# A change to a kernel

A Trainium2 kernel in Tile for eight cores. Each change is traced through the code before it is run; then its result is given, and at the end why.

## The inputs

From the reference program:

~~~python
kernel_name = 'mk_xattn_seq_d1_seqx_r4_cb2151'
~~~

The reference program's inputs, by name, type and shape, before any split over the cores:

~~~text
x: bfloat16 [128, 128, 256]
ctx_1024: bfloat16 [128, 128, 256]
L0_xattn_ln1_g: bfloat16 [256]
L0_xattn_ln1_b: bfloat16 [256]
L0_xattn_ln2_g: bfloat16 [256]
L0_xattn_ln2_b: bfloat16 [256]
L0_xattn_ln3_g: bfloat16 [256]
L0_xattn_ln3_b: bfloat16 [256]
L0_xattn_a1_wq: bfloat16 [256, 256]
L0_xattn_a1_wk: bfloat16 [256, 256]
L0_xattn_a1_wv: bfloat16 [256, 256]
L0_xattn_a1_wo: bfloat16 [256, 256]
L0_xattn_a1_bo: bfloat16 [256]
L0_xattn_a2_wq: bfloat16 [256, 256]
L0_xattn_a2_wk: bfloat16 [256, 256]
L0_xattn_a2_wv: bfloat16 [256, 256]
L0_xattn_a2_wo: bfloat16 [256, 256]
L0_xattn_a2_bo: bfloat16 [256]
L0_xattn_ff_w1: bfloat16 [256, 2048]
L0_xattn_ff_b1: bfloat16 [2048]
L0_xattn_ff_w2: bfloat16 [1024, 256]
L0_xattn_ff_b2: bfloat16 [256]
L0_xattn_d_q1: bfloat16 [1]
L0_xattn_d_k1: bfloat16 [1]
L0_xattn_d_v1: bfloat16 [1]
L0_xattn_d_w1: bfloat16 [1]
L0_xattn_d_q2: bfloat16 [1]
L0_xattn_d_k2: bfloat16 [1]
L0_xattn_d_v2: bfloat16 [1]
L0_xattn_d_w2: bfloat16 [1]
~~~

## The kernel

This version passes the check below. Parts that the changes do not touch are left out, as marked.

~~~python
import numpy as np
import concourse.bass as bass
import concourse.tile as tile
from concourse import mybir
from concourse.masks import make_identity
DT = mybir.dt
A = mybir.AluOpType
AF = mybir.ActivationFunctionType
F32, BF, F16, I8, I16, I32 = DT.float32, DT.bfloat16, DT.float16, DT.int8, DT.int16, DT.int32
NB = 16
NG = 4
D = 256
FF = 1024
KS = 4096.0
EPS = 1e-5
def input_shard_spec():
    return {}
def general_path(nc, tc, fb, ps, x_all, c_all, out, W, vec, bo, dl, rdl, odv, par, epst, ident):
    out_r = out[:, :, :].rearrange("b p d -> (b p) d")
    def ptile(nm, dt=F32, n=512):
        return ps.tile([128, n], dt, name=nm, bufs=2)
    sc, rdw = [], []
    for a in range(2):
        s_ = fb.tile([128, 1], F32, name=f"fs{a}")
        nc.vector.tensor_scalar(out=s_[:], in0=dl[:, 4 * a:4 * a + 1], scalar1=dl[:, 4 * a + 1:4 * a + 2], scalar2=0.25,
                                op0=A.mult, op1=A.mult)
        sc.append(s_)
    vz = fb.tile([128, 8, 48], BF, name="vz")
    nc.vector.memset(vz[:], 0.0)
    with tc.For_i(0, 128, 1) as b:
        rows = bass.ds(b * 128, 128)
        xb = fb.tile([128, D], BF, name="xb")
        nc.sync.dma_start(xb[:], x_all[rows, :])
        cb = fb.tile([128, D], BF, name="cb")
        nc.sync.dma_start(cb[:], c_all[rows, :])
        xf = fb.tile([128, D], F32, name="xf")
        nc.vector.tensor_copy(xf[:], xb[:])
        def tr(src, dst, gam=None, bet=None):
            tp = ptile("mm", BF, 1024)
            for k in range(2):
                nc.tensor.transpose(tp[:, k * 128:(k + 1) * 128], src[:, k * 128:(k + 1) * 128], ident[:])
            for k in range(2):
                if gam is None:
                    nc.vector.tensor_copy(dst[:, k, :], tp[:, k * 128:(k + 1) * 128])
                else:
                    nc.vector.tensor_scalar(out=dst[:, k, :], in0=tp[:, k * 128:(k + 1) * 128], scalar1=gam[:, k:k + 1],
                                            scalar2=bet[:, k:k + 1], op0=A.mult, op1=A.add)
        def ln(n, i):
            stt = fb.tile([128, 6], F32, name="fstt")
            nc.vector.bn_stats(out=stt[:], in_=xf[:])
            mv = fb.tile([128, 2], F32, name="fmv")
            nc.vector.bn_aggr(out=mv[:], in_=stt[:])
            lv = fb.tile([128, 1], F32, name="flv")
            nc.scalar.activation(lv[:], mv[:, 1:2], AF.Ln, bias=epst[:])
            rs = fb.tile([128, 1], F32, name="frs")
            nc.scalar.activation(rs[:], lv[:], AF.Exp, scale=-0.5)
            hn = fb.tile([128, D], BF, name="fhn")
            nc.vector.tensor_scalar(out=hn[:], in0=xf[:], scalar1=mv[:, 0:1], scalar2=rs[:], op0=A.subtract, op1=A.mult)
            hT = fb.tile([128, 2, 128], BF, name=f"fhT{n}")
            tr(hn[:], hT, vec[f"ln{n}_g"], vec[f"ln{n}_b"])
            nc.vector.tensor_tensor(out=xf[:], in0=xf[:], in1=bo[i][:], op=A.add)
            return hT
        cT = fb.tile([128, 2, 128], BF, name="fcT")
        tr(cb[:], cT)
        for a in range(2):
            hT = ln(a + 1, a)
            kvT = hT if a == 0 else cT
            def proj(w, src, rd):
                p = ptile("mm")
                for m in range(2):
                    for k in range(2):
                        nc.tensor.matmul(p[:, m * 128:(m + 1) * 128], lhsT=w[:, k, m * 128:(m + 1) * 128], rhs=src[:, k, :],
                                         start=(k == 0), stop=(k == 1))
                q8 = fb.tile([128, 2, 128], I8, name="fq8", bufs=2)
                nc.scalar.activation(q8[:], p[:, 0:256].rearrange("p (m n) -> p m n", m=2), AF.Identity, scale=rd)
                return q8
            q8 = proj(W[f"a{a + 1}_wq"], hT, rdl[:, 4 * a:4 * a + 1])
            qT = fb.tile([128, 2, 128], BF, name="fqT")
            nc.vector.tensor_copy(qT[:], q8[:])
            k8 = proj(W[f"a{a + 1}_wk"], kvT, rdl[:, 4 * a + 1:4 * a + 2])
            kT = []
            for pr in range(2):
                t = fb.tile([128, 2, 128], BF, name=f"fkT{pr}")
                nc.vector.tensor_scalar(out=t[:], in0=k8[:], scalar1=par[:, pr:pr + 1], scalar2=None, op0=A.mult)
                kT.append(t)
            p = ptile("mm")
            for k in range(2):
                nc.tensor.matmul(p[:, 0:256], lhsT=kvT[:, k, :], rhs=W[f"a{a + 1}_wv"][:, k, :], start=(k == 0), stop=(k == 1))
            v8 = fb.tile([128, 256], I8, name="fv8")
            nc.scalar.activation(v8[:], p[:, 0:256], AF.Identity, scale=rdl[:, 4 * a + 2:4 * a + 3])
            nc.vector.tensor_copy(vz[:].rearrange("p q (a c) -> p q a c", a=3)[:, :, 0:3:2, :],
                                  v8[:].rearrange("p (q a c) -> p q a c", a=2, c=16))
            sim = fb.tile([128, 16, 128], F32, name="fsim")
            for gq in range(4):
                S = ps.tile([128, 4, 128], F32, name="s0")
                for hh in range(4):
                    m, pr = hh // 2, hh % 2
                    nc.tensor.matmul(S[:, hh, :], lhsT=qT[32 * gq:32 * gq + 32, m, :], rhs=kT[pr][32 * gq:32 * gq + 32, m, :],
                                     start=True, stop=True)
                nc.vector.tensor_scalar(out=sim[:, 4 * gq:4 * gq + 4, :], in0=S[:], scalar1=sc[a][:], scalar2=None, op0=A.mult)
            red = fb.tile([128, 16], F32, name="fred", bufs=2)
            nc.vector.tensor_reduce(out=red[:], in_=sim[:], axis=mybir.AxisListType.X, op=A.max)
            nc.vector.tensor_tensor(out=sim[:], in0=sim[:], in1=red[:, :, None].to_broadcast([128, 16, 128]), op=A.subtract)
            nc.scalar.activation(sim[:], sim[:], AF.Exp)
            sm = fb.tile([128, 16], F32, name="fsm")
            nc.vector.tensor_reduce(out=sm[:], in_=sim[:], axis=mybir.AxisListType.X, op=A.add)
            ri = fb.tile([128, 16], F32, name="fri")
            nc.vector.reciprocal(ri[:], sm[:])
            nc.vector.tensor_tensor(out=sim[:], in0=sim[:], in1=ri[:, :, None].to_broadcast([128, 16, 128]), op=A.mult)
            pi_ = fb.tile([128, 16, 128], I32, name="fpi")
            nc.vector.tensor_scalar(out=pi_[:], in0=sim[:], scalar1=rdl[:, 4 * a + 3:4 * a + 4], scalar2=None, op0=A.mult)
            pq = fb.tile([128, 16, 128], BF, name="fpq")
            nc.vector.tensor_scalar(out=pq[:], in0=pi_[:], scalar1=0.0, scalar2=255.0, op0=A.max, op1=A.min)
            pp = fb.tile([128, 16, 128], BF, name="fpp")
            for hf in range(2):
                tp = ptile("mm", BF, 1024)
                for h in range(8):
                    nc.tensor.transpose(tp[:, h * 128:(h + 1) * 128], pq[:, hf * 8 + h, :], ident[:])
                nc.vector.tensor_copy(pp[:, hf * 8:hf * 8 + 8, :], tp[:].rearrange("p (h i) -> p h i", h=8))
            o = ps.tile([128, 2, 2, 128], F32, name="acc", bufs=2)
            for m in range(2):
                for pr in range(2):
                    for gq in range(4):
                        nc.tensor.matmul(o[32 * gq:32 * gq + 32, m, 0, :], lhsT=vz[:, m * 4 + gq, pr * 16:pr * 16 + 32],
                                         rhs=pp[:, 4 * gq + m * 2 + pr, :], start=(pr == 0), stop=(pr == 1), tile_position=(0, 32 * gq))
            oT = fb.tile([128, 2, 128], BF, name="foT")
# ... lines 127 to 132 left out
        u = fb.tile([128, 8, 128], BF, name="fu")
        for j in range(8):
# ... lines 135 to 139 left out
            ge = fb.tile([128, 128], BF, name="fge")
# ... lines 141 to 146 left out
        yb = fb.tile([128, D], BF, name="fyb")
        nc.vector.tensor_tensor(out=yb[:], in0=p[:, 0:256], in1=xf[:], op=A.add)
        nc.sync.dma_start(out_r[rows, :], yb[:])
LAT = 0.16
class Buf:
    __slots__ = ("tag", "users", "t")
    def __init__(self, tag):
        self.tag, self.users, self.t = tag, [], None
class Op:
    __slots__ = ("name", "alts", "deps", "prio", "alloc", "uses", "lat", "mode", "gate", "end", "eng", "start", "hook", "seq")
class Plan:
    def __init__(self, bufs):
        self.ops, self.bufs, self.slack = [], bufs, SLACK
        self.prog, self.window, self.stop = 0, WIN, 32
    def op(self, name, alts, deps=(), prio=0.0, alloc=(), uses=(), lat=0.0, mode=None, gate=None, hook=None):
        o = Op()
        o.name, o.alts, o.prio, o.lat, o.mode, o.gate, o.hook = name, alts, prio, lat, mode, gate, hook
        o.deps = [d for d in deps if d is not None]
        o.alloc, o.uses = list(alloc), list(uses)
        o.end = o.eng = o.start = None
        o.seq = len(self.ops)
        for b in o.alloc + o.uses:
            b.users.append(o)
        self.ops.append(o)
        return o
    def run(self):
        free, live = {}, {t: [] for t in self.bufs}
        todo, order, mode = list(self.ops), [], "E"
        while todo:
            cand = {}
            for o in todo:
                if self.prog < self.stop and o.prio > self.prog + self.window:
                    continue
                if any(d.end is None for d in o.deps) or (o.gate is not None and not o.gate()):
                    continue
                t0, ok = 0.0, True
                for b in o.alloc:
                    lv, n = live[b.tag], self.bufs[b.tag]
# ... lines 185 to 218 left out
        return order
def c_act(n, psum=True, ptr=0):
    return ((61 if psum else 112) + n + 112 * ptr) / 1200.0
def c_dve(n, mode=1, psum=False, ptr=0):
    return ((62 if psum else 66) + 58 * ptr + n / mode) / 960.0
def c_pe(cols, tiled=False):
    return cols / 1950.0 + (0.1 if tiled else 0.03)
def kernel(tc, ins, outs):
    nc = tc.nc
    P = "L0_xattn_"
    x_all = ins["x"][:, :, :].rearrange("b p d -> (b p) d")
    c_all = ins["ctx_1024"][:, :, :].rearrange("b p d -> (b p) d")
    out = outs[0]
    out_v = out[:, :, :].rearrange("(r b) p d -> p r b d", r=8)
    from contextlib import ExitStack
    with ExitStack() as st:
        cpool = st.enter_context(tc.tile_pool(name="cst", bufs=1))
        big = st.enter_context(tc.tile_pool(name="big", bufs=1))
        ek0 = st.enter_context(tc.tile_pool(name="ek0", bufs=1))
        wk = st.enter_context(tc.tile_pool(name="wk", bufs=2))
        fk = st.enter_context(tc.tile_pool(name="fk", bufs=2))
        at = st.enter_context(ExitStack())
        ak = at.enter_context(tc.tile_pool(name="ak", bufs=2))
        ps = st.enter_context(tc.tile_pool(name="ps", bufs=1, space=bass.MemoryType.PSUM))
        dr = st.enter_context(tc.tile_pool(name="dr", bufs=4, space=bass.MemoryType.DRAM))
        e0 = st.enter_context(ExitStack())
        BUFS = {"s0": 1, "s1": 1, "mm": 2, "acc": 2, "hn": 2, "hT": 4, "qT": 2, "kT0": 2, "kT1": 2, "cT": 2, "c_sb": 2,
                "q8": 4, "v8": 3, "e": 5, "rb": 4, "ti": 2, "pp": 3, "oT": 2, "u": 2, "ge": 3, "yo": 4, "ls": 2, "r": 2,
# ... lines 247 to 249 left out
        ACT, DVE, POOL, PE, SP, NIL = "ACT", "DVE", "POOL", "PE", "SP", "NIL"
        W, vec = {}, {}
        pid = nc.sync.partition_id()
        xr = big.tile([128, NB, D], F32, name="xr")
        vps = [big.tile([128, 4, 8, 48], BF, name=f"vp{i}") for i in range(BUFS["vp"])]
        nvp = [0]
        dl_b = cpool.tile([128, 8], BF, name="dl_b")
        dl = cpool.tile([128, 8], F32, name="dl")
        rdl = cpool.tile([128, 8], F32, name="rdl")
        ident = cpool.tile([128, 128], BF, name="ident")
        par = cpool.tile([128, 2], F32, name="par")
        kmask = [cpool.tile([128, 2], F32, name=f"km{a}") for a in range(2)]
        odv = [cpool.tile([128, 1], F32, name=f"od{a}") for a in range(2)]
        mhalf = cpool.tile([128, 4], F32, name="mhalf")
        epst = cpool.tile([128, 1], F32, name="epst")
        zero = cpool.tile([128, 1], F32, name="zero")
        oneh = cpool.tile([128, 8, 32], BF, name="oneh")
        gi = cpool.tile([1, 1], I32, name="gi")
        def load_delta(eng, i):
            nm = ("d_q1", "d_k1", "d_v1", "d_w1", "d_q2", "d_k2", "d_v2", "d_w2")[i]
            eng.dma_start(dl_b[:, i:i + 1], ins[P + nm][:].rearrange("(o k) -> o k", o=1).partition_broadcast(128))
        def conv_delta(a, lo, hi):
            nc.vector.tensor_copy(dl[:, lo:hi], dl_b[:, lo:hi])
            nc.vector.reciprocal(rdl[:, lo:hi], dl[:, lo:hi])
        def masks(a):
            cc = cpool.tile([128, 1], F32, name=f"cc{a}")
            nc.vector.tensor_tensor(out=cc[:], in0=dl[:, 4 * a:4 * a + 1], in1=dl[:, 4 * a + 1:4 * a + 2], op=A.mult)
            nc.vector.tensor_scalar(out=kmask[a][:], in0=par[:], scalar1=cc[:], scalar2=0.25 * KS, op0=A.mult, op1=A.mult)
        def mk_odv(a):
            nc.vector.tensor_tensor(out=odv[a][:], in0=dl[:, 4 * a + 2:4 * a + 3], in1=dl[:, 4 * a + 3:4 * a + 4], op=A.mult)
        def mk_guard():
            gv = cpool.tile([1, 4], F32, name="gv")
            for a in range(2):
                nc.vector.tensor_tensor(out=gv[:, a:a + 1], in0=dl[0:1, 4 * a:4 * a + 1], in1=dl[0:1, 4 * a + 1:4 * a + 2], op=A.mult)
                nc.vector.tensor_copy(gv[:, 2 + a:3 + a], dl[0:1, 4 * a + 3:4 * a + 4])
            gf = cpool.tile([1, 8], F32, name="gf")
            for k, (lo, lim, o_) in enumerate(((0, 36.0 / 65536.0, A.is_lt), (0, 1e-7, A.is_gt), (2, 1e-4, A.is_gt), (2, 1e3, A.is_lt))):
                nc.vector.tensor_scalar(out=gf[:, 2 * k:2 * k + 2], in0=gv[:, lo:lo + 2], scalar1=lim, scalar2=None, op0=o_)
            gs = cpool.tile([1, 1], F32, name="gs")
            nc.vector.tensor_reduce(out=gs[:], in_=gf[:], axis=mybir.AxisListType.X, op=A.add)
            nc.vector.tensor_copy(gi[:], gs[:])
        def setup_dve():
            nc.vector.memset(epst[:], EPS)
            nc.vector.memset(zero[:], 0.0)
            nc.vector.memset(mhalf[:], -0.5)
            for v in vps:
                nc.vector.memset(v[:, :, :, 16:32], 0.0)
        def setup_pool():
            make_identity(nc, ident[:])
            nc.gpsimd.memset(oneh[:], 0.0)
            for hh in range(8):
                nc.gpsimd.memset(oneh[:, hh, hh:hh + 1], 1.0)
            nc.gpsimd.memset(oneh[:, 0, 8:32], 1.0)
        pi = cpool.tile([128, 1], I32, name="pi")
        def setup_par():
            pa = cpool.tile([128, 1], I32, name="pa")
            nc.vector.tensor_scalar(out=pa[:], in0=pi[:], scalar1=16, scalar2=None, op0=A.bitwise_and)
            nc.vector.tensor_scalar(out=par[:, 1:2], in0=pa[:], scalar1=1.0 / 16, scalar2=None, op0=A.mult)
            nc.vector.tensor_scalar(out=par[:, 0:1], in0=par[:, 1:2], scalar1=-1.0, scalar2=1.0, op0=A.mult, op1=A.add)
        def load_vec(eng, nm, k):
            t = cpool.tile([128, k], BF, name="vb_" + nm)
            eng.dma_start(t[:], ins[P + nm][:].rearrange("(k p) -> p k", p=128))
            vec[nm] = (t, cpool.tile([128, k], F32, name="vf_" + nm))
        def cvt_vec(nm):
            t, f = vec[nm]
            nc.gpsimd.tensor_copy(f[:], t[:])
            vec[nm] = f
        def load_w(nm, k, n):
            t = W[nm] = cpool.tile([128, k, n], BF, name="w_" + nm)
            nc.sync.dma_start(t[:], ins[P + nm][:, :].rearrange("(k p) n -> p k n", p=128))
        bo = [cpool.tile([128, D], BF, name=f"bc{i}") for i in range(3)]
        def load_bc(i):
            nc.sync.dma_start(bo[i][:], ins[P + ("a1_bo", "a2_bo", "ff_b2")[i]][:].rearrange("(o k) -> o k", o=1).partition_broadcast(128))
        dma = lambda nm, fn, prio, kb, deps=(), **k: op(nm, [(SP, 0.45, fn)], deps, prio, lat=2.1 + kb / 330.0, **k)
        pool_ = lambda nm, fn, dur, prio, deps=(), **k: op(nm, [(POOL, dur, fn)], deps, prio, **k)
        dve_ = lambda nm, fn, dur, prio, deps=(), **k: op(nm, [(DVE, dur, fn)], deps, prio, **k)
        d_pid = op("pid", [(SP, 1.0, lambda: None)], prio=-99)
        o_tab = op("tab", [(ACT, 1.3, lambda: nc.scalar.preload_act_table_set("natural_log_exp_and_others"))], prio=-99)
        d_dl = [op(f"dl{i}", [(ACT, 0.4, lambda i=i: load_delta(nc.scalar, i))], prio=-98 + i, lat=2.2) for i in range(3)]
        x_g, x_op = {}, {}
        def load_x(g, ts):
            if g not in x_g:
                x_g[g] = big.tile([128, 4, D], BF, name="x_sb", bufs=BUFS["x_sb"])
            n = len(ts)
            nc.sync.dma_start(x_g[g][:, ts[0]:ts[0] + n, :],
                              x_all[bass.ds(pid * 2048 + g * 512 + ts[0] * 128, n * 128), :].rearrange("(t p) d -> p t d", p=128))
        for h in range(2):
            for t in (2 * h, 2 * h + 1):
                x_op[0, t] = None
            o = dma(f"x0{h}", lambda h=h: load_x(0, (2 * h, 2 * h + 1)), -90 + h, 128, [d_pid])
            x_op[0, 2 * h] = x_op[0, 2 * h + 1] = o
        w_op = {}
        def wload(nm, k, n, prio):
            w_op[nm] = dma(nm, lambda: load_w(nm, k, n), prio, k * n * 2 * 128 / 1024.0)
        for i, nm in enumerate(("a1_wq", "a1_wk", "a1_wv")):
            wload(nm, 2, D, -80 + i)
        for g in range(1, NG):
            o = dma(f"x{g}", lambda g=g: load_x(g, (0, 1, 2, 3)), -70 + 2 * g if g < 2 else 4 * g - 9, 256, [d_pid])
            for t in range(4):
                x_op[g, t] = o
        for i in range(3, 8):
            d_dl.append(dma(f"dl{i}", lambda i=i: load_delta(nc.sync, i), -60 + i, 1))
        o_iota = pool_("iota", lambda: nc.gpsimd.iota(pi[:], [[0, 1]], base=0, channel_multiplier=1), 0.2, -99)
        v_op = {}
# ... lines 354 to 356 left out
        for i, (nm, k) in enumerate((("ln2_g", 2), ("ln2_b", 2), ("ln3_g", 2), ("ln3_b", 2), ("ff_b1", 16))):
            o = dma(nm, lambda nm=nm, k=k: load_vec(nc.sync, nm, k), 2.0 + i, 30)
            v_op[nm] = pool_("cv" + nm, lambda nm=nm: cvt_vec(nm), 0.15, 4.0 + i, [o])
        bo_op = [dma(f"bo{i}", lambda i=i: load_bc(i), (-50, 3, 9)[i], 64) for i in range(3)]
        o_id = pool_("setup_pool", setup_pool, 1.2, -95)
        o_sd = dve_("setup_dve", setup_dve, 1.6, -99)
# ... lines 363 to 373 left out
        def tile_of(pool, L, key, buf, shape, dt):
            L[key] = pool.tile(shape, dt, name=buf, bufs=BUFS[buf])
        def layer_norm(i, g, prio, src_of, src_ops, parts=((0, 1, 2, 3),)):
            L = {}
# ... lines 378 to 384 left out
            for pi_, ts in enumerate(parts):
                n = len(ts)
                K = {}
                def stats(ts, K=K, n=n, first=True):
                    if first:
                        K["mv"] = wk.tile([128, n, 2], F32, name=f"mv{n}", bufs=6)
                    for t in ts:
                        stt = wk.tile([128, 6], F32, name="stt", bufs=4)
                        nc.vector.bn_stats(out=stt[:], in_=src_of(t))
                        nc.vector.bn_aggr(out=K["mv"][:, t - K["t0"], :], in_=stt[:])
                K["t0"] = ts[0]
                so, prev = [], None
                for c0 in range(0, n, 2):
                    prev = dve_(f"st{i}{g}{ts[c0]}", lambda tt=ts[c0:c0 + 2], f=(c0 == 0), stats=stats: stats(tt, first=f), 0.92, prio + 0.1,
                                [src_ops[t] for t in ts[c0:c0 + 2]] + [prev])
                    so.append(prev)
                def rstd_pool(K=K, n=n):
                    ve = wk.tile([128, n], F32, name="ve", bufs=4)
                    nc.gpsimd.tensor_scalar(out=ve[:], in0=K["mv"][:, :, 1], scalar1=EPS, scalar2=None, op0=A.add)
                    rs = K["rs"] = wk.tile([128, n], F32, name="rsp", bufs=6)
                    nc.gpsimd.tensor_tensor(out=rs[:], in0=ve[:], in1=mhalf[:, 0:n], op=A.pow)
                    nb = wk.tile([128, n], F32, name="nb", bufs=4)
                    nc.gpsimd.tensor_tensor(out=nb[:], in0=K["mv"][:, :, 0], in1=rs[:], op=A.mult)
                    K["nn"] = wk.tile([128, n], F32, name="nn", bufs=6)
                    nc.gpsimd.tensor_scalar(out=K["nn"][:], in0=nb[:], scalar1=-1.0, scalar2=None, op0=A.mult)
                def rstd_act(K=K, n=n):
                    lv = wk.tile([128, n], F32, name="lv", bufs=2)
                    nc.scalar.activation(lv[:], K["mv"][:, :, 1], AF.Ln, bias=epst[:])
                    K["rs"] = wk.tile([128, n], F32, name="rs", bufs=2)
                    nc.scalar.activation(K["rs"][:], lv[:], AF.Exp, scale=-0.5)
# ... lines 415 to 420 left out
                    def ap_pool(t=t, K=K):
                        k = t - K["t0"]
                        nc.gpsimd.tensor_scalar(out=L["hn"][:, t, :], in0=src_of(t), scalar1=K["rs"][:, k:k + 1],
                                                scalar2=K["nn"][:, k:k + 1], op0=A.mult, op1=A.add)
                    def ap_dve(t=t, K=K, fast=fast):
                        k = t - K["t0"]
                        if fast:
                            nc.vector.tensor_scalar(out=L["hn"][:, t, :], in0=src_of(t), scalar1=K["mv"][:, k, 0:1],
                                                    scalar2=K["rs"][:, k:k + 1], op0=A.subtract, op1=A.mult)
                        else:
                            nc.vector.tensor_scalar(out=L["hn"][:, t, :], in0=src_of(t), scalar1=K["rs"][:, k:k + 1],
                                                    scalar2=K["nn"][:, k:k + 1], op0=A.mult, op1=A.add)
# ... lines 433 to 437 left out
                T = {}
                def tr(ts=ts, T=T, n=n):
                    T["tp"] = ps.tile([128, 2, n * 128], BF, name="mm", bufs=BUFS["mm"])
                    for k in range(2):
                        for t in ts:
                            nc.tensor.transpose(T["tp"][:, k, (t - ts[0]) * 128:(t - ts[0] + 1) * 128], L["hn"][:, t, k * 128:(k + 1) * 128], ident[:])
                to = op(f"tr{i}{g}{pi_}", [(PE, c_pe(n * 256), tr)], [applied[t] for t in ts] + [o_id], prio + 0.5, alloc=[btp], uses=[bhn])
                evs = []
                for k in range(2):
                    def ev(eng, k=k, ts=ts, T=T, n=n):
                        gam, bet = vec[f"ln{i + 1}_g"][:, k:k + 1], vec[f"ln{i + 1}_b"][:, k:k + 1]
                        dst = L["hT"][:, k, ts[0] * 128:(ts[0] + n) * 128]
                        if eng == ACT:
                            nc.scalar.activation(dst, T["tp"][:, k, :], AF.Identity, scale=gam, bias=bet)
                        else:
                            nc.vector.tensor_scalar(out=dst, in0=T["tp"][:, k, :], scalar1=gam, scalar2=bet, op0=A.mult, op1=A.add)
                    evs.append(op(f"hT{i}{g}{pi_}{k}", [(DVE, c_dve(n * 128, 2, True, 2), lambda ev=ev: ev(DVE)),
                                                       (ACT, c_act(n * 128, True, 2), lambda ev=ev: ev(ACT), PEN[3])],
                                  [to, ahT, v_op[f"ln{i + 1}_g"], v_op[f"ln{i + 1}_b"]], prio + 0.6, uses=[btp, bhT]))
                for t in ts:
# ... lines 458 to 460 left out
                def ab(eng, t=t):
                    eng.tensor_tensor(out=xr[:, 4 * g + t, :], in0=src_of(t), in1=bo[i][:], op=A.add)
# ... lines 463 to 465 left out
        def proj(a, g, wn, L, key, bsrc, deps_of, m, prio, part, di):
            n, c0 = len(part) * 128, part[0] * 128
            bmm, bq = Buf("mm"), Buf("q8")
            T = {}
            def mm():
                T["p"] = ps.tile([128, 512], F32, name="mm", bufs=BUFS["mm"])
                for k in range(2):
                    nc.tensor.matmul(T["p"][:, :n], lhsT=W[wn][:, k, m * 128:(m + 1) * 128], rhs=L[key][:, k, c0:c0 + n],
                                     start=(k == 0), stop=(k == 1))
            def ev(eng):
                T["q8"] = ak.tile([128, 512], I8, name="q8", bufs=BUFS["q8"])
                rd = rdl[:, di:di + 1]
                if eng == ACT:
                    nc.scalar.activation(T["q8"][:, :n], T["p"][:, :n], AF.Identity, scale=rd)
                else:
                    nc.vector.tensor_scalar(out=T["q8"][:, :n], in0=T["p"][:, :n], scalar1=rd, scalar2=None, op0=A.mult)
            o = op(f"pj{wn}{g}{m}", [(PE, c_pe(2 * n), mm)], deps_of + [w_op[wn]], prio, alloc=[bmm], uses=[bsrc])
            e_ = op(f"pe{wn}{g}{m}", [(ACT, c_act(n, True, 1), lambda: ev(ACT)), (DVE, c_dve(n, 1, True, 1), lambda: ev(DVE), PEN[2])],
                    [o, o_cd if di < 3 else o_cd2], prio + 0.05, alloc=[bq], uses=[bmm])
            return T, e_, bq, n, c0
        units = []
        for a, g in ORDER:
# ... lines 488 to 491 left out
        def prep(a, g, prio):
# ... lines 493 to 506 left out
            else:
                kv, kvkey, kprio = {}, "cT", prio - 1.5
                bc, bkv, btp = Buf("c_sb"), Buf("cT"), Buf("mm")
                def lc():
                    kv["c"] = ak.tile([128, 4, D], BF, name="c_sb", bufs=BUFS["c_sb"])
                    nc.sync.dma_start(kv["c"][:], c_all[bass.ds(pid * 2048 + g * 512, 512), :].rearrange("(t p) d -> p t d", p=128))
                lo = dma(f"c{g}", lc, prio - 3, 256, [d_pid], alloc=[bc])
                def tr():
                    kv["tp"] = ps.tile([128, 2, 512], BF, name="mm", bufs=BUFS["mm"])
                    for k in range(2):
                        for t in range(4):
                            nc.tensor.transpose(kv["tp"][:, k, t * 128:(t + 1) * 128], kv["c"][:, t, k * 128:(k + 1) * 128], ident[:])
# ... lines 519 to 521 left out
                for k in range(2):
                    evs.append(op(f"cT{g}{k}", [(DVE, c_dve(512, 2, True), lambda k=k: nc.vector.tensor_copy(kv["cT"][:, k, :], kv["tp"][:, k, :])),
                                                (ACT, c_act(512), lambda k=k: nc.scalar.activation(kv["cT"][:, k, :], kv["tp"][:, k, :], AF.Copy))],
                                  [to, ca], kprio + 0.1, uses=[btp, bkv]))
                kvdone = {t: evs for t in range(4)}
            G = {}
            bqT, bk0, bk1, bvp = Buf("qT"), Buf("kT0"), Buf("kT1"), Buf("vp")
            def alloc():
                for nm, dt in (("qT", BF), ("kT0", F16), ("kT1", F16)):
                    G[nm] = ak.tile([128, 2, 512], dt, name=nm, bufs=BUFS[nm])
                G["vp"] = vps[nvp[0] % BUFS["vp"]]
                nvp[0] += 1
# ... lines 534 to 537 left out
            for h_, part in enumerate(parts):
                pu = [us[t] for t in part]
                for m in range(2):
                    T, e_, bq, n, c0 = proj(a, g, f"a{a + 1}_wk", kv, kvkey, bkv, kvdone[part[0]], m, kprio + 0.4 + 0.1 * m, part, 4 * a + 1)
                    for pr in range(2):
                        def kc(eng, T=T, n=n, c0=c0, m=m, pr=pr):
                            dst, sc = G[f"kT{pr}"][:, m, c0:c0 + n], kmask[a][:, pr:pr + 1]
                            if eng == ACT:
                                nc.scalar.activation(dst, T["q8"][:, :n], AF.Identity, scale=sc)
                            elif eng == POOL:
                                nc.gpsimd.tensor_scalar(out=dst, in0=T["q8"][:, :n], scalar1=sc, scalar2=zero[:], op0=A.mult, op1=A.add)
                            else:
                                nc.vector.tensor_scalar(out=dst, in0=T["q8"][:, :n], scalar1=sc, scalar2=None, op0=A.mult)
                        o = op(f"kc{a}{g}{m}{pr}", [(DVE, c_dve(n, 2, False, 1), lambda kc=kc: kc(DVE)), (ACT, c_act(n, False, 1), lambda kc=kc: kc(ACT), PEN[1]), (POOL, 0.05 + n * 0.00137, lambda kc=kc: kc(POOL), PEN[4])],
                               [e_, al, o_km[a]], kprio + 0.45 + 0.1 * m, uses=[bq, (bk0, bk1)[pr]])
                        for u in pu:
                            u["qdeps"].append(o)
                    T, e_, bq, n, c0 = proj(a, g, f"a{a + 1}_wq", L, "hT", bhT, hdone[part[0]], m, prio + 1.4 + 0.1 * m, part, 4 * a)
                    def qc(eng, T=T, n=n, c0=c0, m=m):
                        eng.tensor_copy(G["qT"][:, m, c0:c0 + n], T["q8"][:, :n])
                    o = op(f"qc{a}{g}{m}", [(POOL, 0.03 + n / 960.0, lambda qc=qc: qc(nc.gpsimd)), (DVE, c_dve(n, 2), lambda qc=qc: qc(nc.vector), PEN[0])],
                           [e_, al], prio + 1.45 + 0.1 * m, uses=[bq, bqT])
                    for u in pu:
                        u["qdeps"].append(o)
                for tt in range(part[0] // 2, (part[-1] + 1) // 2):
                    bmm, bv8, T = Buf("mm"), Buf("v8"), {}
                    def vm(tt=tt, T=T):
                        T["p"] = ps.tile([128, 512], F32, name="mm", bufs=BUFS["mm"])
                        for t2 in range(2):
                            t = 2 * tt + t2
                            for k in range(2):
                                nc.tensor.matmul(T["p"][:, t2 * 256:(t2 + 1) * 256], lhsT=kv[kvkey][:, k, t * 128:(t + 1) * 128],
                                                 rhs=W[f"a{a + 1}_wv"][:, k, :], start=(k == 0), stop=(k == 1))
                    def ve(eng, T=T):
                        T["v8"] = ak.tile([128, 512], I8, name="v8", bufs=BUFS["v8"])
                        rd = rdl[:, 4 * a + 2:4 * a + 3]
                        if eng == ACT:
                            nc.scalar.activation(T["v8"][:], T["p"][:], AF.Identity, scale=rd)
                        else:
                            nc.vector.tensor_scalar(out=T["v8"][:], in0=T["p"][:], scalar1=rd, scalar2=None, op0=A.mult)
                    vpr = kprio + 2.0 + 0.2 * tt
                    o = op(f"vm{a}{g}{tt}", [(PE, c_pe(1024), vm)], kvdone[2 * tt] + [w_op[f"a{a + 1}_wv"]], vpr, alloc=[bmm], uses=[bkv])
                    e_ = op(f"ve{a}{g}{tt}", [(ACT, c_act(512, True, 1), lambda ve=ve: ve(ACT)), (DVE, c_dve(512, 1, True, 1), lambda ve=ve: ve(DVE), PEN[2])],
                            [o, o_cd if a == 0 else o_cd2], vpr + 0.05, alloc=[bv8], uses=[bmm])
                    for t2 in range(2):
                        t = 2 * tt + t2
                        def vc(eng, t=t, t2=t2, T=T):
                            dst = G["vp"][:, t, :, :].rearrange("p q (a c) -> p q a c", a=3)
                            eng.tensor_copy(dst[:, :, 0:3:2, :], T["v8"][:, t2 * 256:(t2 + 1) * 256].rearrange("p (q a c) -> p q a c", a=2, c=16))
                        us[t]["vdeps"].append(op(f"vc{a}{g}{t}", [(POOL, 0.34, lambda vc=vc: vc(nc.gpsimd)), (DVE, 0.34, lambda vc=vc: vc(nc.vector), PEN[0])],
                                                 [e_, al, o_sd], vpr + 0.1, uses=[bv8, bvp]))
        S_ = {"burst": None, "qk": 0, "gel": 0}
        can_qk = lambda: S_["burst"] is None
        can_exp = lambda: S_["gel"] == 0
        def bump(k, v):
            def f():
                S_[k] += v
            return f
        last_qk = [None]
        def exp_done():
            S_["qk"] -= 1
            pl.prog += 0.5
        def unit(i):
            u = units[i]
            a, G, b4 = u["a"], u["G"], u["b"] % 4
            u["be"] = be = Buf("e")
            ea = op(f"ea{i}", [(NIL, 0, lambda: tile_of(ak, u, "e", "e", [128, 4, 4, 128], BF))], u["qdeps"][:1] + [last_ea[0]], i, alloc=[be])
            last_ea[0] = ea
            u["ex"] = []
            for h in range(2):
                bs = Buf(f"s{h}")
                def qk(h=h):
                    S = u["S", h] = ps.tile([128, 2, 4, 128], F32, name=f"s{h}")
                    for hh in range(4):
                        m, pr = hh // 2, hh % 2
                        for g2 in range(2):
                            gq = 2 * h + g2
                            nc.tensor.matmul(S[:, g2, hh, :], lhsT=G[f"kT{pr}"][32 * gq:32 * gq + 32, m, b4 * 128:(b4 + 1) * 128],
                                             rhs=G["qT"][32 * gq:32 * gq + 32, m, b4 * 128:(b4 + 1) * 128], start=True, stop=True)
                def ex(h=h):
                    nc.scalar.activation(u["e"][:, 2 * h:2 * h + 2, :, :], u["S", h][:], AF.Exp, scale=1.0 / KS)
                q = op(f"qk{i}{h}", [(PE, c_pe(512, True), qk)], u["qdeps"] + [last_qk[0]], i, alloc=[bs], uses=u["bufs"], gate=can_qk, hook=bump("qk", 1))
                last_qk[0] = q
                u["ex"].append(op(f"ex{i}{h}", [(ACT, c_act(1024), ex)], [q, ea, o_tab], i + 0.05, uses=[bs, be], mode="E", gate=can_exp, hook=exp_done))
        def pair(p):
            us = units[2 * p:2 * p + 2]
            i1 = 2 * p + 1
            a, g, G = us[0]["a"], us[0]["g"], us[0]["G"]
            bsm, bls, br = Buf("acc"), Buf("ls"), Buf("r")
            T = {}
            def sums():
                T["sm"] = ps.tile([128, 128], F32, name="acc", bufs=BUFS["acc"])
                for bb, u in enumerate(us):
                    for hh in range(4):
                        k = 4 * bb + hh
                        for gq in range(4):
                            nc.tensor.matmul(T["sm"][32 * gq:32 * gq + 32, :], lhsT=oneh[:, k, :], rhs=u["e"][:, gq, hh, :],
                                             start=(k == 0), stop=(k == 7), tile_position=(0, 32 * gq))
            def lnr():
                ls = ak.tile([128, 128], F32, name="ls", bufs=BUFS["ls"])
                nc.scalar.activation(ls[:], T["sm"][:], AF.Ln, scale=dl[:, 4 * a + 3:4 * a + 4])
                T["r"] = ak.tile([128, 128], BF, name="r", bufs=BUFS["r"])
                nc.scalar.activation(T["r"][:], ls[:], AF.Exp, scale=-1.0)
            def rdma():
                T["rd"] = dr.tile([128, 128], BF, name="rd")
                nc.sync.dma_start(T["rd"][:], T["r"][:])
            o = op(f"sm{p}", [(PE, 0.9, sums)], us[0]["ex"] + us[1]["ex"] + [o_id], i1 + 0.3, alloc=[bsm], uses=[u["be"] for u in us])
            o = op(f"lnr{p}", [(ACT, 0.62, lnr)], [o, o_cd2], i1 + 0.2, alloc=[bls, br], uses=[bsm], mode="E", gate=can_exp)
            o = dma(f"rd{p}", rdma, i1, 32, [o], uses=[br])
            pps = []
            for bb, u in enumerate(us):
                brb, bti, bpp = Buf("rb"), Buf("ti"), Buf("pp")
                def rbd(bb=bb, u=u):
                    u["rb"] = ak.tile([128, 2048], BF, name="rb", bufs=BUFS["rb"])
                    nc.sync.dma_start(u["rb"][:].rearrange("p (g n) -> p g n", g=4),
                                      T["rd"][:].rearrange("(o g x) i -> o g (x i)", o=1, g=4)[:, :, bb * 512:(bb + 1) * 512].partition_broadcast(128))
                def ti(eng, u=u):
                    u["ti"] = ak.tile([128, 2048], I16, name="ti", bufs=BUFS["ti"])
                    eng.tensor_tensor(out=u["ti"][:], in0=u["e"][:].rearrange("p a b c -> p (a b c)"), in1=u["rb"][:], op=A.mult)
                def pq(u=u):
                    u["pp"] = ak.tile([128, 4, 4, 128], BF, name="pp", bufs=BUFS["pp"])
                    nc.vector.tensor_scalar(out=u["pp"][:].rearrange("p a b c -> p (a b c)"), in0=u["ti"][:], scalar1=255.0, scalar2=None, op0=A.min)
                r = dma(f"rb{p}{bb}", rbd, i1 + 0.1 * bb, 512, [o], alloc=[brb])
                t = op(f"ti{p}{bb}", [(DVE, 1.14, lambda ti=ti: ti(nc.vector)), (POOL, 4.75, lambda ti=ti: ti(nc.gpsimd), PEN[5])], [r], i1 + 1 + 0.1 * bb, alloc=[bti], uses=[brb, u["be"]])
                pps.append(dve_(f"pp{p}{bb}", pq, 0.61, i1 + 1 + 0.1 * bb, [t], alloc=[bpp], uses=[bti]))
                u["bpp"] = bpp
            bo_, boT, bmm = Buf("acc"), Buf("oT"), Buf("mm")
            def av():
                o_ = T["o"] = ps.tile([128, 2, 2, 128], F32, name="acc", bufs=BUFS["acc"])
                for bb, u in enumerate(us):
                    for m in range(2):
                        for pr in range(2):
                            for gq in range(4):
                                nc.tensor.matmul(o_[32 * gq:32 * gq + 32, m, bb, :], lhsT=G["vp"][:, u["b"] % 4, m * 4 + gq, pr * 16:pr * 16 + 32],
                                                 rhs=u["pp"][:, gq, m * 2 + pr, :], start=(pr == 0), stop=(pr == 1), tile_position=(0, 32 * gq))
            def oev(eng):
                T["oT"] = ak.tile([128, 2, 256], BF, name="oT", bufs=BUFS["oT"])
                src = T["o"][:].rearrange("p m b i -> p m (b i)")
                if eng == ACT:
                    nc.scalar.activation(T["oT"][:], src, AF.Identity, scale=odv[a][:])
                else:
                    nc.vector.tensor_scalar(out=T["oT"][:], in0=src, scalar1=odv[a][:], scalar2=None, op0=A.mult)
            def wo():
                T["p"] = ps.tile([128, 512], F32, name="mm", bufs=BUFS["mm"])
                for bb in range(2):
                    for m in range(2):
                        nc.tensor.matmul(T["p"][:, bb * 256:(bb + 1) * 256], lhsT=T["oT"][:, m, bb * 128:(bb + 1) * 128],
                                         rhs=W[f"a{a + 1}_wo"][:, m, :], start=(m == 0), stop=(m == 1))
            def res():
                b = us[0]["b"]
                nc.vector.tensor_tensor(out=xr[:, b:b + 2, :], in0=T["p"][:].rearrange("p (a b) -> p a b", a=2), in1=xr[:, b:b + 2, :], op=A.add)
            t0 = us[0]["b"] % 4
            o = op(f"av{p}", [(PE, 1.0, av)], pps + us[0]["vdeps"] + us[1]["vdeps"], i1 + 1.5, alloc=[bo_], uses=[us[0]["bpp"], us[1]["bpp"], us[0]["bvp"]])
            o = op(f"oT{p}", [(ACT, c_act(512, True, 1), lambda: oev(ACT)), (DVE, c_dve(512, 1, True, 1), lambda: oev(DVE), PEN[2])], [o, o_od[a]], i1 + 1.5,
                   alloc=[boT], uses=[bo_])
            o = op(f"wo{p}", [(PE, c_pe(1024), wo)], [o, w_op[f"a{a + 1}_wo"]], i1 + 1.6, alloc=[bmm], uses=[boT])
            o = dve_(f"res{p}", res, 0.61, i1 + 1.6, [o, xr_op[g, t0], xr_op[g, t0 + 1]], uses=[bmm])
            xr_op[g, t0] = xr_op[g, t0 + 1] = o
            return o
        YO, cch, cc_st = {}, {}, ExitStack()
        pool_ops = []
        def open_cc(k):
            if k:
                cc_st.close()
                at.close()
                ek1 = e0.enter_context(tc.tile_pool(name="ek1", bufs=1, reuse_waits="tile"))
                cch["every"] += [ek1.tile([128, 8, 2, D], BF, name=f"ev{c}") for c in range(4, 8)]
            else:
                cch["every"] = [ek0.tile([128, 8, 2, D], BF, name=f"ev{c}") for c in range(4)]
            cch["cc"] = cc_st.enter_context(tc.collective(replica_groups=[list(range(8))], shared_outs=[e_[:] for e_ in cch["every"][4 * k:4 * k + 4]], sems=4))
        def send(c, k):
            cc, ev = cch["cc"], cch["every"][k]
            sem = cc.sems[k % 4]
            inc = cc.remote_dma_broadcast_einops(ev[:].rearrange("p r t d -> p r (t d)"), YO[c][:].rearrange("p t d -> p (t d)"),
                                                 remote_sem=sem, repeat="R p f -> S p R f")
            cc.wait_inc(sem, inc, acquire=[ev[:]])
        def ff_group(g, n, prio, opened):
            last = n == NG - 1
            L, hdone, bhT, res = layer_norm(2, g, prio, lambda t: xr[:, 4 * g + t, :], {t: xr_op[g, t] for t in range(4)})
            bu, U, us_, hs = Buf("u"), {}, [], hdone[0]
            ua = op(f"ua{g}", [(NIL, 0, lambda: tile_of(fk, U, "u", "u", [128, 8, 512], BF))], hs, prio + 0.9, alloc=[bu])
            prev = None
            for jj in range(4):
                bsg, bsa, T = Buf("s0"), Buf("s1"), {}
                def f1(q_, jj=jj, T=T):
                    ga = T[q_] = ps.tile([128, 2, 512], F32, name=f"s{q_}")
                    for jx in range(2):
                        mt = 2 * jj + jx + (0 if q_ else 8)
                        for k in range(2):
                            nc.tensor.matmul(ga[:, jx, :], lhsT=W["ff_w1"][:, k, mt * 128:(mt + 1) * 128],
                                             rhs=L["hT"][:, k, :], start=(k == 0), stop=(k == 1))
                def h1(jj=jj):
                    S_["gel"] += 2
                    S_["burst"] = g
                def h2(jj=jj):
                    if jj == 3:
                        S_["burst"] = None
                og = op(f"fg{g}{jj}", [(PE, c_pe(2048), lambda f1=f1: f1(0))], hs + [w_op["ff_w1"], prev], prio + 1.0 + 0.02 * jj, alloc=[bsg], uses=[bhT],
                        gate=(lambda: S_["qk"] == 0 and S_["burst"] is None) if jj == 0 else None, hook=h1)
                oa = prev = op(f"fa{g}{jj}", [(PE, c_pe(2048), lambda f1=f1: f1(1))], [og], prio + 1.01 + 0.02 * jj, alloc=[bsa], uses=[bhT], hook=h2)
                for jx in range(2):
                    j, bg = 2 * jj + jx, Buf("ge")
                    def gl(j=j, jx=jx, T=T):
                        T["ge", jx] = fk.tile([128, 512], BF, name="ge", bufs=BUFS["ge"])
                        nc.scalar.activation(T["ge", jx][:], T[0][:, jx, :], AF.Gelu, bias=vec["ff_b1"][:, 8 + j:9 + j])
                    def mu(j=j, jx=jx, T=T):
                        nc.vector.scalar_tensor_tensor(out=U["u"][:, j, :], in0=T[1][:, jx, :], scalar=vec["ff_b1"][:, j:j + 1],
                                                       in1=T["ge", jx][:], op0=A.add, op1=A.mult)
                    o = op(f"gl{g}{j}", [(ACT, c_act(512, True, 1), gl)], [og, v_op["ff_b1"]], prio - 8.0, alloc=[bg], uses=[bsg], mode="G", hook=bump("gel", -1))
                    us_.append(dve_(f"mu{g}{j}", mu, c_dve(512, 1, True, 1), prio - 8.0, [o, oa, ua], uses=[bg, bsa, bu]))
            for t2 in range(2):
                c, k, bmm, byo, T = 2 * g + t2, 2 * n + t2, Buf("mm"), Buf("yo"), {}
                def f2(bb, t2=t2, T=T):
                    if bb == 0:
                        T["p"] = ps.tile([128, 512], F32, name="mm", bufs=BUFS["mm"])
                    t = 2 * t2 + bb
                    for k in range(8):
                        nc.tensor.matmul(T["p"][:, bb * 256:(bb + 1) * 256], lhsT=U["u"][:, k, t * 128:(t + 1) * 128],
                                         rhs=W["ff_w2"][:, k, :], start=(k == 0), stop=(k == 7))
                def yo(c=c, T=T):
                    YO[c] = fk.tile([128, 2, D], BF, name="yo", bufs=BUFS["yo"])
                    nc.vector.tensor_tensor(out=YO[c][:], in0=T["p"][:].rearrange("p (a b) -> p a b", a=2), in1=xr[:, 2 * c:2 * c + 2, :], op=A.add)
                o = op(f"f2{c}", [(PE, c_pe(2048), lambda f2=f2: f2(0))], us_ + [w_op["ff_w2"]], prio + 2.0, alloc=[bmm], uses=[bu])
                o = op(f"f3{c}", [(PE, c_pe(2048), lambda f2=f2: f2(1))], [o], prio + 2.0, uses=[bu, bmm])
                o = dve_(f"yo{c}", yo, 0.61, prio + 2.0, [o, res[2 * t2], res[2 * t2 + 1]], alloc=[byo], uses=[bmm])
                o = op(f"send{c}", [(POOL, 0.3, lambda c=c, k=k: send(c, k))], [o, opened[k // 4]], prio + 2.0, lat=6.0, uses=[byo])
                for bb in range(2):
                    x_ = dma(f"out{c}{bb}", lambda c=c, k=k, bb=bb: nc.sync.dma_start(out_v[:, :, 2 * c + bb, :], cch["every"][k][:, :, bb, :]), prio + 4, 512, [o])
                    if k < 4:
                        pool_ops.append(x_)
        opened = [op("cc0", [(NIL, 0, lambda: open_cc(0))], prio=-99), None]
        done_pairs = []
        for k, (a, g) in enumerate(ORDER):
            prep(a, g, 4 * k - LEAD)
            for i in range(4 * k, 4 * k + 4):
                unit(i)
            done_pairs += [pair(2 * k), pair(2 * k + 1)]
        ffo = [g for a, g in ORDER if a == 1]
        for n, g in enumerate(ffo):
            if n == 2:
                opened[1] = op("cc1", [(NIL, 0, lambda: open_cc(1))], [o for o in pl.ops if o.name[:2] != "cc"] and (done_pairs + pool_ops), 30)
            ff_group(g, n, 4 * ORDER.index((1, g)) + FFOFF[n], opened)
        order = pl.run()
        SPAN[0] = (pl.span, pl)
        engs = {mybir.EngineType.PE, mybir.EngineType.Activation, mybir.EngineType.DVE, mybir.EngineType.Pool, mybir.EngineType.SP}
        with tc.manual_schedule(engines=engs):
            mode = "E"
            for o, fn in order:
                if o.mode == "E" and mode == "G":
                    nc.scalar.preload_act_table_set("natural_log_exp_and_others")
                mode = o.mode or mode
                fn()
        cc_st.close()
        n_ok = nc.values_load(gi[0:1, 0:1], min_val=0, max_val=8)
        e0.close()
        with tc.If(n_ok < 8) as _:
            with tc.tile_pool(name="fb", bufs=1) as fb:
                general_path(nc, tc, fb, ps, x_all, c_all, out, W, vec, bo, dl, rdl, odv, par, epst, ident)
ORDER = [(0, 0), (0, 1), (0, 2), (0, 3), (1, 0), (1, 1), (1, 2), (1, 3)]
LEAD = 6.0
FFOFF = (13, 9, 15, 6)
SPAN = [None]
PEN = [0, 1.5, 0.3, 0, 0, 2]
WIN, SLACK = 6, 0.15
~~~

## The check

Each version is built for the chip and then run in the instruction-level simulator with its race detector on. The run must end, and the outputs must be finite and agree with the reference within bounds. A version can fail by a data race, a semaphore race, a deadlock, NaN or inf, wrong values, a read of memory that it has not written, or a refusal by the build. The simulator fills memory that was never written with NaN and refuses most reads of bytes that still belong to an earlier tile. Tile gives a tile its slot at its first write; tiles of one tag take their slots in the order in which the code first writes them, while other ready work may be reordered; a deadlock over slots is found when the kernel is built.

## Change 1, to the kernel above

~~~diff
--- before.py
+++ after.py
@@ -2,6 +2,7 @@
 import concourse.bass as bass
 import concourse.tile as tile
 from concourse import mybir
+from concourse.libnrt import PhysicalAddress, get_dma_mask_from_physical, logical_to_physical_core_id
 from concourse.masks import make_identity
 DT = mybir.dt
 A = mybir.AluOpType
@@ -708,9 +709,19 @@
         def send(c, k):
             cc, ev = cch["cc"], cch["every"][k]
             sem = cc.sems[k % 4]
-            inc = cc.remote_dma_broadcast_einops(ev[:].rearrange("p r t d -> p r (t d)"), YO[c][:].rearrange("p t d -> p (t d)"),
-                                                 remote_sem=sem, repeat="R p f -> S p R f")
-            cc.wait_inc(sem, inc, acquire=[ev[:]])
+            for arm in tc.SwitchCoreId([mybir.EngineType.Pool], n=ARMS):
+                rank = arm.logical % 8
+                first = PhysicalAddress.from_phys(logical_to_physical_core_id(arm.logical - rank, arm.node_id_4, trn_type="TRN2"), node_id=arm.node_id_4)
+                assert first.rid == arm.pa.rid
+                mask = get_dma_mask_from_physical(arm.pa.phys, first.phys)
+                cc.remote_dma(ev[:, rank, :, :].rearrange("p t d -> p (t d)"), YO[c][:].rearrange("p t d -> p (t d)"),
+                              remote_sem=sem, pid=first.pnc, routing_id=first.rid, dma_engine_mask=mask)
+                if rank == 0:
+                    total = 0
+                    for r in range(8):
+                        ph = logical_to_physical_core_id(arm.logical + r, arm.node_id_4, trn_type="TRN2")
+                        total += bin(get_dma_mask_from_physical(ph, first.phys)).count("1")
+                    cc.wait_inc(sem, total, acquire=[ev[:]])
         def ff_group(g, n, prio, opened):
             last = n == NG - 1
             L, hdone, bhT, res = layer_norm(2, g, prio, lambda t: xr[:, 4 * g + t, :], {t: xr_op[g, t] for t in range(4)})
@@ -799,3 +810,4 @@
 SPAN = [None]
 PEN = [0, 1.5, 0.3, 0, 0, 2]
 WIN, SLACK = 6, 0.15
+ARMS = 128
~~~

### Trace

**Step 1. Hunks.**
- Hunk 1 adds an import: `PhysicalAddress`, `get_dma_mask_from_physical`, `logical_to_physical_core_id`. It touches no memory.
- Hunk 2 rewrites the body of `send(c, k)`. The einops broadcast and its unconditional `cc.wait_inc` go. A 128-way `SwitchCoreId` on Pool replaces them. Each arm issues one `cc.remote_dma` into `ev[:, rank, :, :]` of `first`, and only the rank 0 arm waits. It touches the `ev{k}` tiles, `YO[c]` and `cc.sems[k % 4]`.
- Hunk 3 adds `ARMS = 128` at module level.

**Step 2. Names.** `ARMS` is read only when `send` runs inside `kernel`, after the module has loaded, so its late definition is harmless. `F32`, `mybir`, `tc` and `cch` are unchanged. `first`, `mask`, `rank` and `total` are all assigned before use within an arm.

**Step 3. Shapes of the transfer.** `ev` is `[128, 8, 2, D]` in BF, so `ev[:, rank, :, :]` is `[128, 2, 256]`, rearranged to `[128, 512]`. `YO[c]` is `[128, 2, D]`, rearranged to `[128, 512]`. Both have 128 partitions and 1024 bytes per partition, with the same dtype. Rank 0 writes bytes 0 to 1023 of each partition, rank 3 writes 3072 to 4095, and rank 7 writes 7168 to 8191. The eight slices are disjoint and cover the 8192 bytes of a partition. Does a slice overlap another sender's? It does not.

**Step 4. Which core receives.** For logical core 0, `rank` is 0 and `first` is made from logical 0. For logical 3, `rank = 3` and `arm.logical - rank` is 0. For logical 7 the result is again 0. For logical 127, `rank` is 7 and the base is 120. Within each group of eight, every sender therefore names the same destination, the group's rank 0. The removed call carried `repeat="R p f -> S p R f"`, which filled the R slots on every core S. The new code has no loop over destinations, so each core makes exactly one send per call.

**Step 5. Semaphore total.** On rank 0 the loop runs `r` from 0 to 7 and adds the popcount of `get_dma_mask_from_physical(ph, first.phys)`. Sender `r` uses `get_dma_mask_from_physical(arm.pa.phys, first.phys)`, the same function of the same pair. If each participating engine posts one increment, the sum equals what arrives. The Trainium skill's DMA page describes a semaphore as counting engines whose last descriptor is a strongly ordered +1 after its data. It also gives an ordinary HWDGE DMA extra increments up to 16. For a masked remote DMA it gives no count, so this item stays unproved but internally consistent.

**Step 6. Can two sends share one semaphore wrongly?** `sem = cc.sems[k % 4]` gives semaphores 0 to 3 for k = 0..3, and again 0 to 3 for k = 4..7. The second four belong to the second collective, opened in `open_cc(1)` after `cc_st.close()`. Within one collective each `ev` has its own semaphore. Rank 0 waits once on each, so different increments cannot fill one wait inside a collective.

On ranks 1 to 7 nobody increments these semaphores and nobody waits on them, so no wait there hangs.

**Step 7. Source buffer reuse.** `yo` has `BUFS["yo"]` = 4 and there are eight sends. The fifth `yo` overwrites the slot of the first `YO`. On ranks 1 to 7 the old wait is gone from the path. `YO[c][:]` is still an operand of `cc.remote_dma`, and Tile places the semaphores for tile operands. No printed line contradicts that, so no fault can be set down here.

**Step 8. The waits removed on seven cores.** The deleted line was `cc.wait_inc(sem, inc, acquire=[ev[:]])`, executed on all eight cores. It stood between the arrival of data and the reader. The new one is under `if rank == 0:`. Who reads `ev` afterwards? The unchanged line is `nc.sync.dma_start(out_v[:, :, 2 * c + bb, :], cch["every"][k][:, :, bb, :])`. It is created for `bb` in 0 and 1 for every send and is under no rank test, so SP on every core issues it.

**Step 9. First trip, k = 0, on two cores.** The first `ff_group` has g = 0, n = 0, so c = 0, k = 0.
- On rank 0, eight slices land in `ev0`, Pool waits for `total`, and the two output DMAs read written bytes.
- On rank 1, Pool sends 1024 bytes per partition to rank 0. Its own `ev0` comes from `ek0.tile([128, 8, 2, D], BF, name=f"ev{c}")`.

Is there any other writer of `ev0` on rank 1? There is no memset of it: `setup_dve` covers `epst`, `zero`, `mhalf` and `vps`, and `setup_pool` covers `ident` and `oneh`. No peer names rank 1 as destination, by step 4. All 128 × 8192 bytes are unwritten when SP copies `[:, :, 0, :]` into `out`.

**Step 10. Middle and last trips.** At k = 3, `ev3` in `ek0` repeats this on ranks 1 to 7. At k = 4 to 7 the tiles come from `ek1`, opened after `at.close()` with `reuse_waits="tile"`. Their bytes may be space that `ak` tiles such as `e` or `rb` used, so an output DMA on ranks 1 to 7 would then read data of an earlier tile. Addresses cannot be formed from the printed lines, but either case is a read of bytes with no proper write.

**Step 11. Does something later mend the output on those cores?** `general_path` stores all rows, but it runs only under `tc.If(n_ok < 8)`. With valid deltas the guard counts eight and the branch is skipped. Even if taken, it would come after the bad reads.

**Step 12. Could the build refuse first?** `SwitchCoreId([mybir.EngineType.Pool], n=ARMS)` is traced inside `manual_schedule`. No printed line or page rules on that combination. `assert first.rid == arm.pa.rid` compares two cores of one group of eight, which is one chip by the eight cores per chip, so it plausibly holds. This remains open but is not supported as a failure.

**Step 13. Weighing.** Rank 0 is served consistently. Ranks 1 to 7 are certain, on every schedule, to read an `ev0` that nothing wrote. The NaN fill would also carry into their outputs, but the unwritten read comes before that. The version would survive only if just rank 0's copy were judged and such reads elsewhere went unnoticed. The forecast is a failure by a read of unwritten memory at the first output DMA outside rank 0.

Verdict before the run: it reads memory that it has not written, or goes out of bounds (chance of passing: 23 in 100).

### Result

The version read memory that it had not written, or went out of bounds.

~~~text
concourse.bass_interp.WorkerFailure: Worker process crashed during simulation: 7 (exit code 1)
Worker 7 raised RuntimeError: Attempt to read data for sbuf tensor ev0_151 (id: 28) accessed memory that's uninitialized
~~~

## Trying a fix

Steps 4, 8 and 9 found this fault. The message names worker 7 and `ev0_151`, the `ev0` that step 9 shows unwritten outside rank 0. The repair tried here gives every core all eight slices and a matching count: eight sends per arm, and a `cc.wait_inc` outside the rank test.

~~~diff
--- before.py
+++ after.py
@@ -712,15 +712,13 @@
             for arm in tc.SwitchCoreId([mybir.EngineType.Pool], n=ARMS):
                 rank = arm.logical % 8
-                first = PhysicalAddress.from_phys(logical_to_physical_core_id(arm.logical - rank, arm.node_id_4, trn_type="TRN2"), node_id=arm.node_id_4)
-                assert first.rid == arm.pa.rid
-                mask = get_dma_mask_from_physical(arm.pa.phys, first.phys)
-                cc.remote_dma(ev[:, rank, :, :].rearrange("p t d -> p (t d)"), YO[c][:].rearrange("p t d -> p (t d)"),
-                              remote_sem=sem, pid=first.pnc, routing_id=first.rid, dma_engine_mask=mask)
-                if rank == 0:
-                    total = 0
-                    for r in range(8):
-                        ph = logical_to_physical_core_id(arm.logical + r, arm.node_id_4, trn_type="TRN2")
-                        total += bin(get_dma_mask_from_physical(ph, first.phys)).count("1")
-                    cc.wait_inc(sem, total, acquire=[ev[:]])
+                total = 0
+                for r in range(8):
+                    peer = PhysicalAddress.from_phys(logical_to_physical_core_id(arm.logical - rank + r, arm.node_id_4, trn_type="TRN2"), node_id=arm.node_id_4)
+                    assert peer.rid == arm.pa.rid
+                    mask = get_dma_mask_from_physical(arm.pa.phys, peer.phys)
+                    cc.remote_dma(ev[:, rank, :, :].rearrange("p t d -> p (t d)"), YO[c][:].rearrange("p t d -> p (t d)"),
+                                  remote_sem=sem, pid=peer.pnc, routing_id=peer.rid, dma_engine_mask=mask)
+                    total += bin(get_dma_mask_from_physical(peer.phys, arm.pa.phys)).count("1")
+                cc.wait_inc(sem, total, acquire=[ev[:]])
         def ff_group(g, n, prio, opened):
             last = n == NG - 1
~~~

Each core now receives slice r from sender r for all eight r, and each arm announces the popcounts of the masks towards its own core, so the output DMAs wait for all 8192 bytes per partition. The risks are the growth to eight sends in each of 128 arms, and a mask whose popcount differs from the increments that a remote DMA posts. The failing version built with the same call form, so a pass is likelier. Chance of passing: 73 in 100.

The patched version was refused by the build.

~~~text
(TensorTensor: I-3198)Source Kernel "test_kernel:timed_kernel"File "kernel.py",line 657 [ERROR] [NCC_EBIR028] Integer TensorTensor operation mult requires matching dtypes for all operands, got in0=bfloat16 in1=bfloat16 out=int16 - All operands of an integer TensorTensor operation on Pool must have the same dtype. Shift operations are the exception where in1 (shift amount) must be uint32.
~~~

### A second try, on top of the first

The run reports no unwritten `ev0`; the build refused before showing whether the first patch cured that fault. The message is complete. Line 657 of the patched version, counting back from the hunk's line numbers, is `eng.tensor_tensor(out=u["ti"][:], ...)`: `in0` is the BF tile `e`, `in1` the BF tile `rb`, `out` the I16 tile `ti`, with `A.mult`. Pool must have equal dtypes there, and the plan chose the alternative `ti(nc.gpsimd)`. Neither change 1 nor the first patch touches that line or its costs; why the original kernel's build accepted it is not shown. The repair tried here keeps this multiply off Pool. The DVE alternative already exists, needs no wider tile and keeps the conversion to I16 in one step. The other printed Pool `tensor_tensor` calls, in `rstd_pool`, are F32 throughout.

~~~diff
--- before.py
+++ after.py
@@ -660,5 +660,5 @@
                     nc.vector.tensor_scalar(out=u["pp"][:].rearrange("p a b c -> p (a b c)"), in0=u["ti"][:], scalar1=255.0, scalar2=None, op0=A.min)
                 r = dma(f"rb{p}{bb}", rbd, i1 + 0.1 * bb, 512, [o], alloc=[brb])
-                t = op(f"ti{p}{bb}", [(DVE, 1.14, lambda ti=ti: ti(nc.vector)), (POOL, 4.75, lambda ti=ti: ti(nc.gpsimd), PEN[5])], [r], i1 + 1 + 0.1 * bb, alloc=[bti], uses=[brb, u["be"]])
+                t = op(f"ti{p}{bb}", [(DVE, 1.14, lambda ti=ti: ti(nc.vector))], [r], i1 + 1 + 0.1 * bb, alloc=[bti], uses=[brb, u["be"]])
                 pps.append(dve_(f"pp{p}{bb}", pq, 0.61, i1 + 1 + 0.1 * bb, [t], alloc=[bpp], uses=[bti]))
                 u["bpp"] = bpp
~~~

With one alternative, `plan.run` can place `ti` only on DVE, where the same call with the same dtypes is already offered, so the refused instruction cannot be emitted. The planned order changes, which could disturb slot order, but the plan keeps its dependences and buffer counts. A further build refusal, or a remote count that does not match the masks, may still be hidden behind this one. A pass is somewhat likelier than not. Chance of passing: 66 in 100.

The patched version passed the check.

The last run confirms that both faults are gone: each core receives eight slices, the announced popcount total is reached on each core, and `ti` on DVE builds. The patched version was not run on a chip.

The patch cures the fault. It gives up the Pool alternative of `ti` and the sending to rank 0 alone. The removal of the Pool alternative was never run without the first patch. The lines of `Plan.run` that choose an engine are left out, so the placement of `ti` on Pool is known from the build's message alone. Why the kernel before the change was accepted stays unexplained.

One wording needs correcting:

- "The other printed Pool `tensor_tensor` calls, in `rstd_pool`, are F32 throughout": `ab` also calls `eng.tensor_tensor`, with `bo[i]` in BF and `xr` in F32. Its engine is chosen in left-out lines, and its output is not an integer.

## Why change 1 failed

By the check's rule on unwritten memory, the SBUF bytes that a DMA reads must have been written in that core's memory, by the core itself or by a peer. Before the change, `repeat="R p f -> S p R f"` pushed to every core. The count does not replace that writer: `cc.wait_inc` only declares a gain in the rank 0 arm, and the join pads the other arms up to it.

The second run showed another fault, in a line that change 1 leaves alone. By its message, an integer TensorTensor operation on Pool needs one dtype for all operands, except for shifts. An alternative that the plan picks has to be legal on its engine.

On a chip, ranks 1 to 7 would copy stale SBUF bytes to `out` while rank 0 is correct. Whether those seven outputs are used is not printed, and no chip run was made.

The trace in hindsight. The forecast was right. Steps 4 and 9 decided it: one destination, eight readers.

- Step 1, "only the rank 0 arm waits": that arm only declares the count; no arm waits for it, and the readers of `ev` after the join do.
- Step 6, "nobody increments these semaphores and nobody waits on them": no peer does, but the join pads the missing arms, and the output DMAs after it wait for the padded total.
- Step 7, "the old wait is gone from the path": `acquire=[ev[:]]` never ordered reuse of `YO`.
- Step 8, "executed on all eight cores": `wait_inc` executed nothing; it declared a count. Its heading "The waits removed on seven cores" fails likewise.
- Step 9, "Pool waits for `total`": Pool is not held; the SP readers of `ev0` wait.

The patched version's pass closes step 12: the build accepts the switch inside `manual_schedule`, and the assertion on `rid` holds for every peer. It also supports the counting rule of step 5, now applied on each core to the masks towards that core. No step looked at the Pool alternative of `ti`, which the build refused in the second run. Step 10's earlier-tile case was a guess, not run.

To carry over. When a broadcast becomes a send to one core, list every core that still reads the receive buffer and find the writer of its bytes there; a count that the join has padded on a core does not show that data arrived there.
